# A change to a kernel

A Trainium2 kernel in raw Bass. Each change is traced through the code before it is run; then its result is given, and at the end why.

## The kernel

This version passes the check below. Parts that the changes do not touch are left out, as marked.

~~~python
from contextlib import ExitStack
import concourse.bass as bass
from concourse import mybir
F32 = mybir.dt.float32
F32R = mybir.dt.float32r
F16 = mybir.dt.float16
I32 = mybir.dt.int32
ALU = mybir.AluOpType
ACT = mybir.ActivationFunctionType
AX = mybir.AxisListType
RMAX = bass.bass_isa.ReduceOp.max
HEADS = 20
N_IP = 4
SEM_SCALE = 0.5
EPS = 1e-12
HG = 4
SUB = 4
TILE = 512
LN_PSCALE = 10.39720770839918
K_SCALE = 4.0
G_SCALE = 256.0
RSQRT_MAGIC = 1597463007.0
X_EARLY = 3
TINY = 1e-37
def xattn_kernel(nc, x, ctx_in, mask, W_q, W_k, W_v, W_kip, W_vip, W_out, b_out, out):
    B, S, C = x.shape
    T_ALL, E = ctx_in.shape[1:]
    T = T_ALL - N_IP
    DH = C // HEADS
    P = 128
    CC = C // P
    EC = E // P
    NI = S // TILE
    SLOTS = NI * CC
    GK = HG * T_ALL
    XW = T + N_IP + 1 + DH
    COL_G, COL_ONE, COL_V = T, T + N_IP, T + N_IP + 1
    SPLIT = P - T
    IPR = HEADS * N_IP
    HALF = C // 2
    SCALE = float(DH) ** -0.5
    kt_d = nc.dram_tensor("kt_d", (2, P, CC * B * T_ALL), F32, kind="Internal").ap()
    x_d = nc.dram_tensor("x_d", (B, 2, P, HEADS, XW), F16, kind="Internal").ap()
    vw_d = nc.dram_tensor("vw_d", (B, 2, IPR, C), F16, kind="Internal").ap()
    b_d = nc.dram_tensor("b_d", (2, C), F16, kind="Internal").ap()
    top = ExitStack()
    with top:
        def tensors(stack):
            def sb(name, shape, dt):
                return stack.enter_context(nc.sbuf_tensor(name, shape, dt))
            return sb
        sb = tensors(top)
        def psum(name, dt=F32, cols=512):
            return top.enter_context(nc.psum_tensor(name, [P, cols], dt))
        def sem(name):
            return top.enter_context(nc.semaphore(name))
        ps_S2 = psum("ps_S", cols=1024)
        ps_U2 = psum("ps_U", cols=1024)
        ps_S = [ps_S2[:, 0:512], ps_S2[:, 512:1024]]
# ... lines 60 to 65 left out
        def here():
            return (nc.sbuf_base + 31) // 32 * 32
        wq = [sb("wq_hi", [P, CC, C], F32R)]
        wq_lo_at = here()
        wq.append(sb("wq_lo", [P, CC, C], F32R))
        wo, wo_at = [], []
# ... lines 72 to 74 left out
        mask_sb = sb("mask_sb", [P, S // P], F32)
# ... lines 76 to 81 left out
        late0 = sb("x_in23", [P, 2 * SUB * C], F32)
# ... lines 83 to 90 left out
def prologue(nc, top, g):
    P, B, S, C, E, T, T_ALL, CC, EC = (g[k] for k in "P B S C E T T_ALL CC EC".split())
    XW, COL_G, COL_ONE, COL_V, IPR, HALF, DH, SPLIT = (
        g[k] for k in "XW COL_G COL_ONE COL_V IPR HALF DH SPLIT".split())
    ps_S, ps_U, ps_Q, ps_M, ps_O, ps_O2, ps_S2 = (g[k] for k in "ps_S ps_U ps_Q ps_M ps_O ps_O2 ps_S2".split())
    ident, wq, wo, mask_sb, inv_out, inv_eps, ip_unit = (
        g[k] for k in "ident wq wo mask_sb inv_out inv_eps ip_unit".split())
# ... lines 98 to 100 left out
    GI = HG * N_IP
    N16 = B * N_IP
    GROUPS, GW = 4, 32
    QUART = E // 4
    PASSES = ((0, 0), (0, 1), (1, 0))
    stack = ExitStack()
    with stack:
        def sb(name, shape, dt):
            return stack.enter_context(nc.sbuf_tensor(name, shape, dt))
        def sem(name):
            return stack.enter_context(nc.semaphore(name))
# ... lines 112 to 118 left out
        w_raw = sb("w_raw", [P, CC, C], F32)
        wk_hi = [nc.alloc_sbuf_tensor_at(f"wk_hi{k}", [P, EC, P], F32R, offset=at) for k, at in enumerate(g["wo_at"])]
        wv_hi = nc.alloc_sbuf_tensor_at("wv_hi", [P, EC, C], F32R, offset=g["late1_at"])
        TE, TP = T + 1, T_ALL + 1
        ctx_sum = nc.alloc_sbuf_tensor_at("ctx_sum", [P, EC, B, T_ALL], F32, offset=g["wq_lo_at"])
        ctxT = [sb("ctxT", [P, EC, B, TP], F32R),
                nc.alloc_sbuf_tensor_at("ctx_lo", [P, EC, B, TP], F32R, offset=g["x_in1_at"])]
        ipn = sb("ipn", [N16, E], F32)
        ipT = sb("ipT", [P, EC, GW], F32)
        parts = [sb(f"parts{k}", [P, C], F32) for k in range(2)]
        fold = sb("fold", [P, N16], F32)
        ss = sb("ss", [P, 32], F32)
        amax = sb("amax", [P, 24], F32)
# ... lines 132 to 135 left out
        kg_raw = sb("kg_raw", [T, B, T_ALL], F32)
        kg16 = sb("kg16", [T, B, 2, T_ALL + 1], F16)
        vip_bd = sb("vip_bd", [P, CC, B, HG, N_IP], F32)
        b_raw = sb("b_raw", [CC, P], F32)
# ... lines 140 to 145 left out
        ld_ip, ld_wkip, ld_wvip, ld_wq, ld_wo, ld_b, ld_mask = (
            sem(n) for n in "ld_ip ld_wkip ld_wvip ld_wq ld_wo ld_b ld_mask".split())
        ld_wv = [sem(f"ld_wv{m}") for m in range(CC)]
        w_hi_done, w_lo_done = sem("w_hi_done"), sem("w_lo_done")
        zeroed, made_ident, made_fold, bd_zero, ip_zero, kbd_zero, kbd_set, ip_ready, tr_ready, tr_hi, tr_lo = (
            sem(n) for n in "zeroed made_ident made_fold bd_zero ip_zero kbd_zero kbd_set ip_ready tr_ready tr_hi tr_lo".split())
        ipn_ready, ipt_ready, ctx_summed, ipt_read, kip_parts, kip_copied = (
            sem(n) for n in "ipn_ready ipt_ready ctx_summed ipt_read kip_parts kip_copied".split())
        k_ready, k_hi, k_lo, kg_ready, kg_read, kg16_hi, kg16_ready = (
            sem(n) for n in "k_ready k_hi k_lo kg_ready kg_read kg16_hi kg16_ready".split())
        vt_ready, vt_read, vt_max, v_ready, xg_hi, xg_lo, xv_hi, xv_lo = (
            sem(n) for n in "vt_ready vt_read vt_max v_ready xg_hi xg_lo xv_hi xv_lo".split())
        vip_parts, vip_copied, vipt_ready, vip_read, vw_ready, vw_hi, vw_lo = (
            sem(n) for n in "vip_parts vip_copied vipt_ready vip_read vw_ready vw_hi vw_lo".split())
        wq_hi, wq_lo, wo_hi, wo_lo, b_hi, b_lo = (sem(n) for n in "pwq_hi pwq_lo pwo_hi pwo_lo pb_hi pb_lo".split())
        dve, local_max, all_max, scaled, w_scaled, vw_scaled, kt_stored, stored, sq_ready = (
            sem(n) for n in "dve local_max all_max scaled w_scaled vw_scaled kt_stored stored sq_ready".split())
# ... lines 163 to 166 left out
        ps_parts = [ps_Q, ps_O2]
        VC = (CC - 1) * P
        with nc.Block() as block:
            @block.sync
            def _(sp):
# ... lines 172 to 175 left out
                    cols = slice(m * P, (m + 1) * P)
                    sp.dma_start(w_k[:, :, cols], g["W_k"][:, cols].rearrange("(c p) n -> p c n", p=P)).then_inc(ld_wk[m], 16)
                sp.dma_start(w_ip[:], g["W_kip"].rearrange("(c p) n -> p c n", p=P)).then_inc(ld_wkip, 16)
                sp.dma_start(w_raw[:], g["W_q"].rearrange("(c p) n -> p c n", p=P)).then_inc(ld_wq, 16)
                for m in range(CC):
                    cols = slice(m * P, (m + 1) * P)
                    sp.dma_start(w_v[:, :, cols], g["W_v"][:, cols].rearrange("(c p) n -> p c n", p=P)).then_inc(ld_wv[m], 16)
                sp.dma_start(b_raw[:], g["b_out"].rearrange("(a n) -> a n", a=CC)).then_inc(ld_b, 16)
                sp.dma_start(mask_sb[:], g["mask"].rearrange("(k p) -> p k", p=P),
                             allow_slow_non_contiguous=True).then_inc(ld_mask, 16)
                sp.wait_ge(kip_parts, 2)
                sp.dma_start(w_ip[:], g["W_vip"].rearrange("(c p) n -> p c n", p=P)).then_inc(ld_wvip, 16)
                sp.wait_ge(k_hi, CC + 1)
                sp.wait_ge(k_lo, CC + 1)
                for part in range(2):
                    sp.dma_start(kt_d[part].rearrange("p (c b t) -> p c b t", c=CC, b=B),
                                 kt[part][:].bitcast(F32)).then_inc(kt_stored, 16)
                sp.wait_ge(wq_hi, 1)
                sp.wait_ge(wq_lo, 1)
                sp.dma_start(w_raw[:], g["W_out"].rearrange("(c p) n -> p c n", p=P)).then_inc(ld_wo, 16)
                sp.wait_ge(kt_stored, 32)
                sp.wait_ge(kbd_set, 2 * HG)
                sp.dma_start(x_in0[:], g["x"][0, 0:TILE].rearrange("(s p) c -> p s c", p=P)).then_inc(x_loaded0, 16)
# ... lines 199 to 212 left out
            def _(pool):
                nc.gpsimd.memset(ident[:], 0.0).then_inc(zeroed, 1)
                pool.wait_ge(zeroed, 1)
                nc.gpsimd.affine_select(out=ident[:], in_=ident[:], compare_op=ALU.not_equal, fill=1.0, base=0,
                                        pattern=[[-1, P]], channel_multiplier=1).then_inc(made_ident, 1)
                nc.gpsimd.memset(ipT[:], 0.0).then_inc(ip_zero, 1)
                nc.gpsimd.memset(vip_bd[:], 0.0).then_inc(bd_zero, 1)
                nc.gpsimd.memset(kbd[:].bitcast(F32), 0.0).then_inc(kbd_zero, 1)
                pool.wait_ge(tr_hi, EC)
                pool.wait_ge(tr_lo, EC)
                nc.gpsimd.tensor_tensor(ctx_sum[:], ctxT[0][:, :, :, 0:T_ALL].bitcast(F32), ctxT[1][:, :, :, 0:T_ALL].bitcast(F32),
                                        ALU.add).then_inc(ctx_summed, 1)
                pool.wait_ge(local_max, 1)
                nc.gpsimd.partition_all_reduce(amax[:, 2:3], amax[:, 0:1], P, RMAX).then_inc(all_max, 1)
                pool.wait_ge(kbd_zero, 1)
                pool.wait_ge(k_hi, CC + 1)
                pool.wait_ge(k_lo, CC + 1)
                for part in range(2):
                    for h in range(HG):
                        r = slice(h * DH, (h + 1) * DH)
                        nc.gpsimd.tensor_copy(kbd[r, part, :, h * T_ALL:(h + 1) * T_ALL],
                                              kt[part][r, :, 0, :].bitcast(F32)).then_inc(kbd_set, 1)
                pool.wait_ge(kbd_set, 2 * HG)
                pool.wait_ge(kg16_ready, 1)
                for b in range(2):
                    nc.gpsimd.tensor_copy(xb[0][:, b, 1, :, 0:COL_V],
                                          kg16[:, b, 1, :].unsqueeze(1).to_broadcast([T, HEADS, COL_V])).then_inc(xg_lo, 1)
                for k, (total, own) in enumerate(((20, 17), (21, 18), (14, 13), (19, 16), (3, 1))):
                    pool.wait_ge(local_max, k + 2)
                    nc.gpsimd.partition_all_reduce(amax[:, total:total + 1], amax[:, own:own + 1], P, RMAX).then_inc(all_max, 1)
                pool.wait_ge(vt_ready, CC)
                for part, done in ((0, xg_hi), (1, xg_lo)):
                    for b in range(2, B):
# ... lines 246 to 248 left out
            def _(act):
                for b in range(B):
                    nc.scalar.dma_start(ipn[b * N_IP:(b + 1) * N_IP, :], ctx_in[b, T:T_ALL, :]).then_inc(ld_ip, 16)
                def key_weights(m):
                    act.wait_ge(ld_wk[m], 16)
                    nc.scalar.activation(wk_hi[m % 2][:], w_k[:, :, m * P:(m + 1) * P], ACT.Copy).then_inc(w_hi_done, 1)
                def value_weights(m):
                    act.wait_ge(ld_wv[m], 16)
                    nc.scalar.activation(wv_hi[:, :, m * P:(m + 1) * P], w_v[:, :, m * P:(m + 1) * P],
                                         ACT.Copy).then_inc(w_hi_done, 1)
# ... lines 259 to 267 left out
                for c in range(CC):
                    act.wait_ge(k_ready, c + 1)
                    nc.scalar.activation(kt[0][:, c, :, 0:T],
                                         ps_U[c % 2][:, 0:B * TE].rearrange("p (b t) -> p b t", b=B)[:, :, 0:T],
                                         ACT.Copy).then_inc(k_hi, 1)
                    if c + 2 < CC:
                        key_weights(c + 2)
                value_weights(0)
                act.wait_ge(kip_parts, 1)
                nc.scalar.activation(parts[0][:, 0:HALF], ps_parts[0][:, 0:HALF], ACT.Copy).then_inc(kip_copied, 1)
                act.wait_ge(ipt_ready, 1)
                act.wait_ge(ctx_summed, 1)
                nc.scalar.activation(ctx_sum[:, :, :, T:T_ALL],
                                     ps_M[:, 0:EC * N16].rearrange("p (c b n) -> p c b n", c=EC, b=B),
                                     ACT.Copy).then_inc(ipt_read, 1)
                act.wait_ge(k_ready, CC + 1)
                nc.scalar.activation(kt[0][:, :, :, T:T_ALL],
                                     ps_Q[:, 0:CC * N16].rearrange("p (c b n) -> p c b n", c=CC, b=B),
                                     ACT.Copy).then_inc(k_hi, 1)
                act.wait_ge(ld_wq, 16)
                nc.scalar.activation(wq[0][:], w_raw[:], ACT.Copy).then_inc(wq_hi, 1)
                for b in range(B):
                    act.wait_ge(kg_ready, b + 1)
                    nc.scalar.activation(kg_raw[:, b, :], ps_S[b % 2][0:T, 0:T_ALL], ACT.Copy).then_inc(kg_read, 1)
                    value_weights(b + 1)
                def value_columns(m):
                    act.wait_ge(vt_ready, m + 1)
                    nc.scalar.activation(vT[:, m, :].rearrange("p (b t) -> p b t", b=B),
                                         ps_vt[m % 2][:, 0:B * TE].rearrange("p (b t) -> p b t", b=B)[:, :, 0:T], ACT.Copy).then_inc(vt_read, 1)
                def gram_hi(b):
                    nc.scalar.activation(xb[b // 2][:, b % 2, 0, :, 0:COL_V],
                                         kg16[:, b, 0, :].unsqueeze(1).to_broadcast([T, HEADS, COL_V]),
                                         ACT.Copy).then_inc(xg_hi, 1)
                def value_words(n):
                    c, h = divmod(n, 2)
                    act.wait_ge(vw_ready, n + 1)
                    nc.scalar.activation(vw[0][:, c, h * HALF:(h + 1) * HALF], ps_vw[n % 4][0:B * GI, 0:HALF],
                                         ACT.Copy, scale=ss[0:B * GI, 12:13]).then_inc(vw_hi, 1)
                value_columns(0)
                act.wait_ge(kg16_ready, 1)
                gram_hi(0)
                gram_hi(1)
                value_columns(1)
                act.wait_ge(vip_parts, 1)
                nc.scalar.activation(parts[1][:, 0:HALF], ps_parts[0][:, 0:HALF], ACT.Copy).then_inc(vip_copied, 1)
                value_columns(2)
                act.wait_ge(w_scaled, 1)
                nc.scalar.activation(wo[0][:], w_raw[:], ACT.Copy, scale=ss[:, 11:12]).then_inc(wo_hi, 1)
                value_columns(3)
                act.wait_ge(vw_scaled, 1)
                for n in range(4):
                    value_words(n)
                nc.scalar.activation(b_sp[0][:], b_raw[:], ACT.Copy, scale=ss[0:CC, 12:13]).then_inc(b_hi, 1)
                value_columns(4)
                for n in range(4, 2 * CC):
                    value_words(n)
                act.wait_ge(v_ready, B)
                act.wait_ge(scaled, 1)
                for pair in range(B // 2):
                    nc.scalar.activation(xb[pair][:, :, 0, (CC - 1) * HG:HEADS, COL_V:XW],
                                         ps_Q[0:T, pair * 2 * P:(pair + 1) * 2 * P].rearrange("t (b h d) -> t b h d", b=2, d=DH),
                                         ACT.Copy, scale=ss[0:T, 10:11]).then_inc(xv_hi, 1)
                for b in range(B):
                    nc.scalar.activation(xb[b // 2][:, b % 2, 0, 0:(CC - 1) * HG, COL_V:XW],
# ... lines 332 to 334 left out
            def _(v):
                chain = [0]
                def link(ins):
                    chain[0] += 1
                    ins.then_inc(dve, 1)
                    v.wait_ge(dve, chain[0])
# ... lines 341 to 347 left out
                def weights_lo(low, one, high, m, n):
                    cols = slice(m * P, (m + 1) * P)
                    v.wait_ge(w_hi_done, n + 1)
                    nc.vector.tensor_tensor(low[:, :, cols], one[:, :, cols], high.bitcast(F32),
                                            ALU.subtract).then_inc(w_lo_done, 1)
                def key_weights(m):
                    weights_lo(wk_lo, w_k, wk_hi[m % 2][:], m, m)
                def value_weights(m):
                    weights_lo(wv_lo, w_v, wv_hi[:, :, m * P:(m + 1) * P], m, CC + m)
                def key_lo(c):
                    v.wait_ge(k_hi, c + 1)
                    nc.vector.tensor_tensor(kt[1][:, c, :, 0:T],
                                            ps_U[c % 2][:, 0:B * TE].rearrange("p (b t) -> p b t", b=B)[:, :, 0:T],
                                            kt[0][:, c, :, 0:T].bitcast(F32), ALU.subtract).then_inc(k_lo, 1)
# ... lines 362 to 374 left out
                def newton(times):
                    for _ in range(times):
                        link(nc.vector.tensor_tensor(t, y, y, ALU.mult))
                        link(nc.vector.scalar_tensor_tensor(out=t, in0=t, scalar=-0.5, in1=sq, op0=ALU.mult, op1=ALU.mult))
                        link(nc.vector.scalar_tensor_tensor(out=y, in0=t, scalar=1.5, in1=y, op0=ALU.add, op1=ALU.mult))
                def context_max(q):
                    link(nc.vector.tensor_reduce(amax[0:T_ALL, 4 + q:5 + q],
                                                 g["late0"][0:T_ALL, q * E:(q + 1) * E], AX.X, ALU.max,
                                                 apply_absolute_value=True))
# ... lines 384 to 410 left out
                link(nc.vector.tensor_scalar(inv_eps, ss[:, 4:5], 1.0 / (EPS * K_SCALE ** 0.5), None, ALU.mult))
                v.wait_ge(kip_parts, 2)
                nc.vector.tensor_copy(parts[0][:, HALF:C], ps_parts[1][:, 0:HALF]).then_inc(kip_copied, 1)
                v.wait_ge(k_hi, CC + 1)
                nc.vector.tensor_tensor(kt[1][:, :, :, T:T_ALL],
                                        ps_Q[:, 0:CC * N16].rearrange("p (c b n) -> p c b n", c=CC, b=B),
                                        kt[0][:, :, :, T:T_ALL].bitcast(F32), ALU.subtract).then_inc(k_lo, 1)
                value_weights(0)
                v.wait_ge(wq_hi, 1)
                v.wait_ge(kg_ready, B)
                nc.vector.tensor_tensor(wq[1][:], w_raw[:], wq[0][:].bitcast(F32), ALU.subtract).then_inc(wq_lo, 1)
                value_weights(1)
                v.wait_ge(kg_read, B)
                columns = ((0, T, ss[0:T, 8:9]), (T, T_ALL, ss[0:T, 9:10]))
                for c0, c1, sc in columns:
# ... lines 426 to 432 left out
                    link(last)
                nc.vector.memset(ss[:, 15:16], 0.0).then_inc(kg16_ready, 1)
                value_weights(2)
                value_weights(3)
                def value_max(m):
                    v.wait_ge(vt_read, m + 1)
                    nc.vector.tensor_reduce(amax[:, 8 + m:9 + m], vT[:, m, :], AX.X, ALU.max,
                                            apply_absolute_value=True).then_inc(vt_max, 1)
                def words_lo(n):
                    c, h = divmod(n, 2)
                    cols = slice(h * HALF, (h + 1) * HALF)
                    v.wait_ge(vw_hi, n + 1)
                    nc.vector.scalar_tensor_tensor(out=vw[1][:, c, cols], in0=ps_vw[n % 4][0:B * GI, 0:HALF],
                                                   scalar=ss[0:B * GI, 12:13], in1=vw[0][:, c, cols],
                                                   op0=ALU.mult, op1=ALU.subtract).then_inc(vw_lo, 1)
                value_max(0)
                value_weights(4)
                v.wait_ge(ld_b, 16)
                nc.vector.tensor_reduce(amax[0:CC, 17:18], b_raw[:], AX.X, ALU.max, apply_absolute_value=True).then_inc(local_max, 1)
                v.wait_ge(ld_mask, 16)
                nc.vector.tensor_reduce(amax[:, 18:19], mask_sb[:], AX.X, ALU.max, apply_absolute_value=True).then_inc(local_max, 1)
                v.wait_ge(ld_wo, 16)
                nc.vector.tensor_reduce(amax[:, 13:14], w_raw[:].rearrange("p c n -> p (c n)"), AX.X, ALU.max,
                                        apply_absolute_value=True).then_inc(local_max, 1)
                value_max(1)
                v.wait_ge(vip_parts, 2)
                nc.vector.tensor_copy(parts[1][:, HALF:C], ps_parts[1][:, 0:HALF]).then_inc(vip_copied, 1)
                v.wait_ge(all_max, 4)
                link(nc.vector.tensor_scalar(ss[:, 17:18], amax[:, 14:15], 1e-9, None, ALU.max))
                link(nc.vector.tensor_scalar(ss[:, 18:19], amax[:, 20:21], 1e-9, None, ALU.max))
# ... lines 463 to 467 left out
                link(nc.vector.reciprocal(ss[:, 23:24], ss[:, 19:20]))
                link(nc.vector.tensor_scalar(ss[:, 27:28], ss[:, 17:18], 4.0 * DH / 2 ** 14, None, ALU.mult))
                link(nc.vector.tensor_scalar(ss[:, 28:29], ss[:, 18:19], 2.0 / 2 ** 14, None, ALU.mult))
                v.wait_ge(vipt_ready, 1)
                nc.vector.tensor_reduce(amax[:, 16:17], ps_M[:, 0:CC * N16], AX.X, ALU.max,
                                        apply_absolute_value=True).then_inc(local_max, 1)
                v.wait_ge(bd_zero, 1)
                for j in range(HG):
# ... lines 476 to 484 left out
                nc.vector.reciprocal(ss[:, 12:13], ss[:, 18:19]).then_inc(vw_scaled, 1)
                v.wait_ge(vw_scaled, 1)
                link(nc.vector.tensor_scalar(ss[:, 24:25], ss[:, 23:24], ss[:, 12:13], ss[:, 17:18], ALU.mult, ALU.mult))
                value_max(2)
                v.wait_ge(wo_hi, 1)
                nc.vector.scalar_tensor_tensor(out=wo[1][:], in0=w_raw[:], scalar=ss[:, 11:12], in1=wo[0][:],
                                               op0=ALU.mult, op1=ALU.subtract).then_inc(wo_lo, 1)
                for n in range(4):
                    words_lo(n)
                value_max(3)
                v.wait_ge(b_hi, 1)
                nc.vector.scalar_tensor_tensor(out=b_sp[1][:], in0=b_raw[:], scalar=ss[0:CC, 12:13], in1=b_sp[0][:],
                                               op0=ALU.mult, op1=ALU.subtract).then_inc(b_lo, 1)
                value_max(4)
                v.wait_ge(vt_max, CC)
                nc.vector.tensor_reduce(amax[:, 1:2], amax[:, 8:8 + CC], AX.X, ALU.max).then_inc(local_max, 1)
                for n in range(4, 8):
                    words_lo(n)
                v.wait_ge(all_max, 6)
                link(nc.vector.tensor_scalar(ss[:, 5:6], amax[:, 3:4], 1e-9, None, ALU.max))
                link(nc.vector.tensor_scalar(ss[:, 5:6].bitcast(I32), ss[:, 5:6].bitcast(I32), 0x7F800000, None,
                                             ALU.bitwise_and))
                link(nc.vector.reciprocal(ss[:, 7:8], ss[:, 5:6]))
                nc.vector.tensor_scalar(ss[:, 10:11], ss[:, 7:8], float(2 ** 14), ss[:, 24:25], ALU.mult, ALU.min).then_inc(scaled, 1)
                for n in range(8, 2 * CC):
                    words_lo(n)
                for b in range(B):
                    v.wait_ge(xv_hi, B // 2)
# ... lines 513 to 530 left out
            def _(pe):
                def partial_sums(weights, done):
                    for h in range(2):
                        for c in range(EC):
                            r = slice(c % GROUPS * GW, c % GROUPS * GW + GW)
                            last = nc.tensor.matmul(ps_parts[h][r, 0:HALF], ipT[:, c], weights[:, c, h * HALF:(h + 1) * HALF],
                                                    start=c < GROUPS, stop=c >= EC - GROUPS)
                        last.then_inc(done, 1)
                def project(bank, high, low, n):
                    for a, part in PASSES:
                        pe.wait_ge(w_lo_done if a else w_hi_done, n + 1)
                        for c in range(EC):
                            last = nc.tensor.matmul(bank[:, 0:B * TE].rearrange("p (b t) -> p b t", b=B),
                                                    (low if a else high)[:, c], ctxT[part][:, c, :, 0:TE],
                                                    start=(a, part, c) == (0, 0, 0), stop=(a, c) == (1, EC - 1))
                    return last
                def values(m):
                    if m >= 2:
                        pe.wait_ge(vt_read, m - 1)
                    cols = slice(m * P, (m + 1) * P)
                    project(ps_vt[m % 2], wv_hi[:, :, cols], wv_lo[:, :, cols], CC + m).then_inc(vt_ready, 1)
                def value_words(n):
                    c, h = divmod(n, 2)
                    if n >= 4:
                        pe.wait_ge(vw_lo, n - 3)
                    nc.tensor.matmul(ps_vw[n % 4][0:B * GI, 0:HALF], vip_bd[:, c].rearrange("p b j n -> p (b j n)"),
                                     w_raw[:, c, h * HALF:(h + 1) * HALF], start=True, stop=True).then_inc(vw_ready, 1)
# ... lines 558 to 584 left out
                    last = nc.tensor.matmul(ps_Q[:, m * N16:(m + 1) * N16], parts[0][:, m * P:(m + 1) * P], fold[:],
                                            start=True, stop=True)
                last.then_inc(k_ready, 1)
                pe.wait_ge(ipt_read, 1)
                for b in range(B):
                    if b >= 2:
                        pe.wait_ge(kg_read, b - 1)
                    for c in range(EC):
                        last = nc.tensor.matmul(ps_S[b % 2][0:T, 0:T_ALL], ctx_sum[:, c, b, 0:T], ctx_sum[:, c, b, :],
                                                start=c == 0, stop=c == EC - 1)
                    last.then_inc(kg_ready, 1)
                pe.wait_ge(k_lo, CC)
                values(0)
                values(1)
                pe.wait_ge(k_lo, CC + 1)
                pe.wait_ge(ld_wvip, 16)
                partial_sums(w_ip, vip_parts)
                values(2)
                pe.wait_ge(vip_copied, 2)
                for m in range(CC):
                    last = nc.tensor.matmul(ps_M[:, m * N16:(m + 1) * N16], parts[1][:, m * P:(m + 1) * P], fold[:],
                                            start=True, stop=True)
                last.then_inc(vipt_ready, 1)
                values(3)
                pe.wait_ge(vip_read, HG)
                pe.wait_ge(kg_read, B)
                pe.wait_ge(ld_wo, 16)
                for n in range(4):
                    value_words(n)
                values(4)
                for n in range(4, 2 * CC):
                    value_words(n)
                pe.wait_ge(vt_read, CC)
                for b, one in enumerate(ps_vals):
# ... lines 619 to 631 left out
def main_loop(nc, top, g):
    P, B, S, C, T, T_ALL, CC = (g[k] for k in "P B S C T T_ALL CC".split())
    XW, COL_G, COL_ONE, COL_V, IPR, HALF, DH, SPLIT = (
        g[k] for k in "XW COL_G COL_ONE COL_V IPR HALF DH SPLIT".split())
    NI, SLOTS, GK, SCALE = (g[k] for k in "NI SLOTS GK SCALE".split())
    ps_S2, ps_U2, ps_Q, ps_M = (g[k] for k in "ps_S2 ps_U2 ps_Q ps_M".split())
    ident, wq, wo, mask_sb, inv_out, inv_eps, ip_unit = (
        g[k] for k in "ident wq wo mask_sb inv_out inv_eps ip_unit".split())
    kt_d, x_d, vw_d, b_d, x, out, kbd, xb = (g[k] for k in "kt_d x_d vw_d b_d x out kbd xb".split())
    kt_d = kt_d.rearrange("k p (c b t) -> p k c b t", c=CC, b=B)
    TILES, ALL_SLOTS, PAIRS = NI * B, SLOTS * B, 2 * SLOTS * B
    STEPS = 2 * CC
    OUTS = 2 * SUB
    X_RING, XT_RING, AT_RING, P_RING, SIP_RING, PH_RING, PT_RING = NI, 8, 10, 3, 3, 2, 2
    VW_RING = IT_RING = 2
    LU = 2
    PASSES = ((0, 0), (0, 1), (1, 0))
    STACK = (P, 2 * T - SPLIT)
    LO_B = T - SPLIT
    NH = SUB * HG
    Q_MMS = [(c, a, m) for c in range(CC) for a, m in PASSES]
    Q_PARTS = (Q_MMS[:7], Q_MMS[7:])
    IP_LO = P - IPR
    IP_STACK = (P, IPR - IP_LO + IPR + 2)
    O_MMS = [(k, a, m) for k in range(CC) for a, m in PASSES] + [(CC, tile, tile) for tile in range(2)]
    O_PIECES = (O_MMS[:6], O_MMS[6:12], O_MMS[12:])
    END_PARTS = (O_MMS[:6], O_MMS[6:12], O_MMS[12:15], O_MMS[15:])
    def sb(name, shape, dt):
        return top.enter_context(nc.sbuf_tensor(name, shape, dt))
    def sem(name):
        return top.enter_context(nc.semaphore(name))
# ... lines 663 to 713 left out
    FIRST, LAST = -4, PAIRS + 8
    XT_AT = {-10: 0, -9: 1, -8: 2, -3: 3, -2: 4}
    OUT_AT = {6: ((0, 0), (0, 1)), 7: ((0, 2), (1, 0)), 8: ((1, 1), (1, 2)), 9: ((2, 0), (2, 1), (2, 2)),
              10: ((3, 0), (3, 1)), 11: ((3, 2), (4, 0)), 12: ((4, 1), (4, 2)), 13: ((5, 0), (5, 1), (5, 2)),
              14: ((6, 0), (6, 1), (6, 2)), 15: ((7, 0), (7, 1), (7, 2))}
    OUT_FROM = min(OUT_AT)
    END_AT = {0: ((0, 0), (1, 0)), 1: ((2, 0), (3, 0)), 2: ((0, 1), (1, 1)), 3: ((2, 1), (3, 1)),
              4: ((4, 0), (4, 1)), 5: ((5, 0), (5, 1)),
              6: ((6, 0), (6, 1), (7, 0), (7, 1), *((half, part) for part in (2, 3) for half in range(OUTS)))}
    ENDS = PAIRS + max(END_AT)
    STORE_AT = {10: 0, 13: 1, 15: 2, 17: 3}
    LOAD_AT = (-19, -16, -14, -12)
    IP_AT = 5
    VW_AT = 8
    def pair_of(p):
        return p if 0 <= p < PAIRS else None
    def slot_of(n):
        return n // 2 if n % 2 == 0 and 0 <= n // 2 < ALL_SLOTS else None
    def q_at(p):
        part = (p + 1) % 2
        m = slot_of(p + 3 - part)
        return None if m is None else (m, part)
    def x_at(p):
        if p == FIRST:
            return [(0, c) for c in range(CC)]
        return [(j, c) for at, c in XT_AT.items() for j in range(1, TILES) if STEPS * j + at == p]
    def x_bank(j, c):
        return ps_M if j else g["x_bank0"][c]
    def out_at(p):
        i, at = divmod(p - OUT_FROM, STEPS)
        return [(i - 1, half, piece) for half, piece in OUT_AT[at + OUT_FROM]] if 0 <= i - 1 < TILES - 1 else []
    def ip_at(p):
        i, at = divmod(p - IP_AT, STEPS)
        return i - 1 if at == 0 and 0 <= i - 1 < TILES else None
    def ring(sems, n):
        return sems[n % len(sems)], 16 * (n // len(sems) + 1)
    def rows(dram, i):
        return dram[i // NI].rearrange("(i s p) c -> i p s c", s=SUB, p=P)[i % NI]
    with nc.Block() as block:
# ... lines 753 to 759 left out
            def store_output(i, q):
                sp.wait_ge(o_added, OUTS * i + 2 * q + 2)
                sp.dma_start(rows(out, i)[:, q], x_in[i % X_RING][:, q, :]).then_inc(x_stored[i % X_RING], 16)
            def store_outputs(p):
                for i in range(TILES - 1):
                    if p - STEPS * (i + 1) in STORE_AT:
                        store_output(i, STORE_AT[p - STEPS * (i + 1)])
# ... lines 767 to 902 left out
        def _(pool):
# ... lines 904 to 908 left out
            NEWTON = 3
            LINKS = 4 * NEWTON - 1
# ... lines 911 to 966 left out
            def lo_part(dst, src, hi, hi_done, n, signal):
                v.wait_ge(hi_done, n)
                nc.vector.tensor_tensor(dst, src, hi.bitcast(F32), ALU.subtract).then_inc(signal, 1)
            def f_link(m, k):
                v.wait_ge(f_step, 4 * m + k)
# ... lines 972 to 1099 left out
                            last = nc.tensor.matmul(g["ps_S"][j][:, 0:GK], qT[slot % 2][a][:, q * P:(q + 1) * P],
                                                    kbd[:, m, slot % CC, :], start=(a, m) == PASSES[0],
                                                    stop=(a, m) == PASSES[-1])
# ... lines 1103 to 1183 left out
_INS = ["x", "ctx_2048", "fside_S_0", "L0_xattn_W_q", "L0_xattn_W_k", "L0_xattn_W_v", "L0_xattn_W_k_ip",
        "L0_xattn_W_v_ip", "L0_xattn_W_out", "L0_xattn_b_out"]
def kernel(**inputs):
# ... lines 1187 to 1192 left out
    for name in _INS:
        a = _np.ascontiguousarray(inputs[name])
        arrays[f"in_{name}_dram"] = a
        args.append(nc.dram_tensor(f"in_{name}_dram", a.shape, _mybir.dt.from_np(a.dtype), kind="ExternalInput").ap())
    args.append(nc.dram_tensor("out_0_dram", inputs["x"].shape, _mybir.dt.float32, kind="ExternalOutput").ap())
# ... lines 1198 to 1201 left out
~~~

## The check

Each version is built for the chip and then run in the instruction-level simulator with its race detector on. The run must end, and the outputs must be finite and agree with the reference within bounds. A version can fail by a data race, a semaphore race, a deadlock, NaN or inf, wrong values, a read of memory that it has not written, or a refusal by the build. The simulator fills memory that was never written with NaN and refuses most reads of bytes that still belong to an earlier tile.

## Change 1, to the kernel above

~~~diff
--- before.py
+++ after.py
@@ -120,7 +120,8 @@
         wk_hi = [nc.alloc_sbuf_tensor_at(f"wk_hi{k}", [P, EC, P], F32R, offset=at) for k, at in enumerate(g["wo_at"])]
         wv_hi = nc.alloc_sbuf_tensor_at("wv_hi", [P, EC, C], F32R, offset=g["late1_at"])
         TE, TP = T + 1, T_ALL + 1
-        ctx_sum = nc.alloc_sbuf_tensor_at("ctx_sum", [P, EC, B, T_ALL], F32, offset=g["wq_lo_at"])
+        ctx_sum = g["late0"][:, 0:EC * B * T_ALL].rearrange("p (c b t) -> p c b t", c=EC, b=B)
+        w_q = nc.alloc_sbuf_tensor_at("w_q", [P, CC, C], F32, offset=g["wq_lo_at"])
         ctxT = [sb("ctxT", [P, EC, B, TP], F32R),
                 nc.alloc_sbuf_tensor_at("ctx_lo", [P, EC, B, TP], F32R, offset=g["x_in1_at"])]
         ipn = sb("ipn", [N16, E], F32)
@@ -176,13 +177,14 @@
                     cols = slice(m * P, (m + 1) * P)
                     sp.dma_start(w_k[:, :, cols], g["W_k"][:, cols].rearrange("(c p) n -> p c n", p=P)).then_inc(ld_wk[m], 16)
                 sp.dma_start(w_ip[:], g["W_kip"].rearrange("(c p) n -> p c n", p=P)).then_inc(ld_wkip, 16)
-                sp.dma_start(w_raw[:], g["W_q"].rearrange("(c p) n -> p c n", p=P)).then_inc(ld_wq, 16)
+                sp.dma_start(w_q[:], g["W_q"].rearrange("(c p) n -> p c n", p=P)).then_inc(ld_wq, 16)
                 for m in range(CC):
                     cols = slice(m * P, (m + 1) * P)
                     sp.dma_start(w_v[:, :, cols], g["W_v"][:, cols].rearrange("(c p) n -> p c n", p=P)).then_inc(ld_wv[m], 16)
                 sp.dma_start(b_raw[:], g["b_out"].rearrange("(a n) -> a n", a=CC)).then_inc(ld_b, 16)
                 sp.dma_start(mask_sb[:], g["mask"].rearrange("(k p) -> p k", p=P),
                              allow_slow_non_contiguous=True).then_inc(ld_mask, 16)
+                sp.dma_start(w_raw[:], g["W_out"].rearrange("(c p) n -> p c n", p=P)).then_inc(ld_wo, 16)
                 sp.wait_ge(kip_parts, 2)
                 sp.dma_start(w_ip[:], g["W_vip"].rearrange("(c p) n -> p c n", p=P)).then_inc(ld_wvip, 16)
                 sp.wait_ge(k_hi, CC + 1)
@@ -190,9 +192,6 @@
                 for part in range(2):
                     sp.dma_start(kt_d[part].rearrange("p (c b t) -> p c b t", c=CC, b=B),
                                  kt[part][:].bitcast(F32)).then_inc(kt_stored, 16)
-                sp.wait_ge(wq_hi, 1)
-                sp.wait_ge(wq_lo, 1)
-                sp.dma_start(w_raw[:], g["W_out"].rearrange("(c p) n -> p c n", p=P)).then_inc(ld_wo, 16)
                 sp.wait_ge(kt_stored, 32)
                 sp.wait_ge(kbd_set, 2 * HG)
                 sp.dma_start(x_in0[:], g["x"][0, 0:TILE].rearrange("(s p) c -> p s c", p=P)).then_inc(x_loaded0, 16)
@@ -218,12 +217,12 @@
                 nc.gpsimd.memset(ipT[:], 0.0).then_inc(ip_zero, 1)
                 nc.gpsimd.memset(vip_bd[:], 0.0).then_inc(bd_zero, 1)
                 nc.gpsimd.memset(kbd[:].bitcast(F32), 0.0).then_inc(kbd_zero, 1)
+                pool.wait_ge(local_max, 1)
+                nc.gpsimd.partition_all_reduce(amax[:, 2:3], amax[:, 0:1], P, RMAX).then_inc(all_max, 1)
                 pool.wait_ge(tr_hi, EC)
                 pool.wait_ge(tr_lo, EC)
-                nc.gpsimd.tensor_tensor(ctx_sum[:], ctxT[0][:, :, :, 0:T_ALL].bitcast(F32), ctxT[1][:, :, :, 0:T_ALL].bitcast(F32),
+                nc.gpsimd.tensor_tensor(ctx_sum, ctxT[0][:, :, :, 0:T_ALL].bitcast(F32), ctxT[1][:, :, :, 0:T_ALL].bitcast(F32),
                                         ALU.add).then_inc(ctx_summed, 1)
-                pool.wait_ge(local_max, 1)
-                nc.gpsimd.partition_all_reduce(amax[:, 2:3], amax[:, 0:1], P, RMAX).then_inc(all_max, 1)
                 pool.wait_ge(kbd_zero, 1)
                 pool.wait_ge(k_hi, CC + 1)
                 pool.wait_ge(k_lo, CC + 1)
@@ -232,14 +231,20 @@
                         r = slice(h * DH, (h + 1) * DH)
                         nc.gpsimd.tensor_copy(kbd[r, part, :, h * T_ALL:(h + 1) * T_ALL],
                                               kt[part][r, :, 0, :].bitcast(F32)).then_inc(kbd_set, 1)
+                def all_reduce(k, total, own):
+                    pool.wait_ge(local_max, k + 2)
+                    nc.gpsimd.partition_all_reduce(amax[:, total:total + 1], amax[:, own:own + 1], P, RMAX).then_inc(all_max, 1)
                 pool.wait_ge(kbd_set, 2 * HG)
+                all_reduce(0, 20, 17)
+                all_reduce(1, 21, 18)
+                all_reduce(2, 14, 13)
                 pool.wait_ge(kg16_ready, 1)
                 for b in range(2):
                     nc.gpsimd.tensor_copy(xb[0][:, b, 1, :, 0:COL_V],
                                           kg16[:, b, 1, :].unsqueeze(1).to_broadcast([T, HEADS, COL_V])).then_inc(xg_lo, 1)
-                for k, (total, own) in enumerate(((20, 17), (21, 18), (14, 13), (19, 16), (3, 1))):
-                    pool.wait_ge(local_max, k + 2)
-                    nc.gpsimd.partition_all_reduce(amax[:, total:total + 1], amax[:, own:own + 1], P, RMAX).then_inc(all_max, 1)
+                pool.wait_ge(xg_lo, 2)
+                all_reduce(3, 19, 16)
+                all_reduce(4, 3, 1)
                 pool.wait_ge(vt_ready, CC)
                 for part, done in ((0, xg_hi), (1, xg_lo)):
                     for b in range(2, B):
@@ -272,9 +277,13 @@
                                          ACT.Copy).then_inc(k_hi, 1)
                     if c + 2 < CC:
                         key_weights(c + 2)
+                    if c == CC - 2:
+                        act.wait_ge(ld_wq, 16)
+                        nc.scalar.activation(wq[0][:], w_q[:], ACT.Copy).then_inc(wq_hi, 1)
                 value_weights(0)
                 act.wait_ge(kip_parts, 1)
                 nc.scalar.activation(parts[0][:, 0:HALF], ps_parts[0][:, 0:HALF], ACT.Copy).then_inc(kip_copied, 1)
+                value_weights(1)
                 act.wait_ge(ipt_ready, 1)
                 act.wait_ge(ctx_summed, 1)
                 nc.scalar.activation(ctx_sum[:, :, :, T:T_ALL],
@@ -284,12 +293,6 @@
                 nc.scalar.activation(kt[0][:, :, :, T:T_ALL],
                                      ps_Q[:, 0:CC * N16].rearrange("p (c b n) -> p c b n", c=CC, b=B),
                                      ACT.Copy).then_inc(k_hi, 1)
-                act.wait_ge(ld_wq, 16)
-                nc.scalar.activation(wq[0][:], w_raw[:], ACT.Copy).then_inc(wq_hi, 1)
-                for b in range(B):
-                    act.wait_ge(kg_ready, b + 1)
-                    nc.scalar.activation(kg_raw[:, b, :], ps_S[b % 2][0:T, 0:T_ALL], ACT.Copy).then_inc(kg_read, 1)
-                    value_weights(b + 1)
                 def value_columns(m):
                     act.wait_ge(vt_ready, m + 1)
                     nc.scalar.activation(vT[:, m, :].rearrange("p (b t) -> p b t", b=B),
@@ -303,22 +306,27 @@
                     act.wait_ge(vw_ready, n + 1)
                     nc.scalar.activation(vw[0][:, c, h * HALF:(h + 1) * HALF], ps_vw[n % 4][0:B * GI, 0:HALF],
                                          ACT.Copy, scale=ss[0:B * GI, 12:13]).then_inc(vw_hi, 1)
+                value_weights(2)
                 value_columns(0)
+                for b in range(B):
+                    act.wait_ge(kg_ready, b + 1)
+                    nc.scalar.activation(kg_raw[:, b, :], ps_S[b % 2][0:T, 0:T_ALL], ACT.Copy).then_inc(kg_read, 1)
+                    if b + 3 < CC:
+                        value_weights(b + 3)
                 act.wait_ge(kg16_ready, 1)
                 gram_hi(0)
                 gram_hi(1)
                 value_columns(1)
                 act.wait_ge(vip_parts, 1)
                 nc.scalar.activation(parts[1][:, 0:HALF], ps_parts[0][:, 0:HALF], ACT.Copy).then_inc(vip_copied, 1)
-                value_columns(2)
                 act.wait_ge(w_scaled, 1)
                 nc.scalar.activation(wo[0][:], w_raw[:], ACT.Copy, scale=ss[:, 11:12]).then_inc(wo_hi, 1)
-                value_columns(3)
+                for m in range(2, CC):
+                    value_columns(m)
                 act.wait_ge(vw_scaled, 1)
                 for n in range(4):
                     value_words(n)
                 nc.scalar.activation(b_sp[0][:], b_raw[:], ACT.Copy, scale=ss[0:CC, 12:13]).then_inc(b_hi, 1)
-                value_columns(4)
                 for n in range(4, 2 * CC):
                     value_words(n)
                 act.wait_ge(v_ready, B)
@@ -411,15 +419,21 @@
                 link(nc.vector.tensor_scalar(inv_eps, ss[:, 4:5], 1.0 / (EPS * K_SCALE ** 0.5), None, ALU.mult))
                 v.wait_ge(kip_parts, 2)
                 nc.vector.tensor_copy(parts[0][:, HALF:C], ps_parts[1][:, 0:HALF]).then_inc(kip_copied, 1)
+                value_weights(0)
                 v.wait_ge(k_hi, CC + 1)
                 nc.vector.tensor_tensor(kt[1][:, :, :, T:T_ALL],
                                         ps_Q[:, 0:CC * N16].rearrange("p (c b n) -> p c b n", c=CC, b=B),
                                         kt[0][:, :, :, T:T_ALL].bitcast(F32), ALU.subtract).then_inc(k_lo, 1)
-                value_weights(0)
+                value_weights(1)
                 v.wait_ge(wq_hi, 1)
-                v.wait_ge(kg_ready, B)
-                nc.vector.tensor_tensor(wq[1][:], w_raw[:], wq[0][:].bitcast(F32), ALU.subtract).then_inc(wq_lo, 1)
-                value_weights(1)
+                nc.vector.tensor_tensor(wq[1][:], w_q[:], wq[0][:].bitcast(F32), ALU.subtract).then_inc(wq_lo, 1)
+                v.wait_ge(ld_b, 16)
+                nc.vector.tensor_reduce(amax[0:CC, 17:18], b_raw[:], AX.X, ALU.max, apply_absolute_value=True).then_inc(local_max, 1)
+                v.wait_ge(ld_mask, 16)
+                nc.vector.tensor_reduce(amax[:, 18:19], mask_sb[:], AX.X, ALU.max, apply_absolute_value=True).then_inc(local_max, 1)
+                v.wait_ge(ld_wo, 16)
+                nc.vector.tensor_reduce(amax[:, 13:14], w_raw[:].rearrange("p c n -> p (c n)"), AX.X, ALU.max,
+                                        apply_absolute_value=True).then_inc(local_max, 1)
                 v.wait_ge(kg_read, B)
                 columns = ((0, T, ss[0:T, 8:9]), (T, T_ALL, ss[0:T, 9:10]))
                 for c0, c1, sc in columns:
@@ -433,7 +447,6 @@
                     link(last)
                 nc.vector.memset(ss[:, 15:16], 0.0).then_inc(kg16_ready, 1)
                 value_weights(2)
-                value_weights(3)
                 def value_max(m):
                     v.wait_ge(vt_read, m + 1)
                     nc.vector.tensor_reduce(amax[:, 8 + m:9 + m], vT[:, m, :], AX.X, ALU.max,
@@ -446,17 +459,6 @@
                                                    scalar=ss[0:B * GI, 12:13], in1=vw[0][:, c, cols],
                                                    op0=ALU.mult, op1=ALU.subtract).then_inc(vw_lo, 1)
                 value_max(0)
-                value_weights(4)
-                v.wait_ge(ld_b, 16)
-                nc.vector.tensor_reduce(amax[0:CC, 17:18], b_raw[:], AX.X, ALU.max, apply_absolute_value=True).then_inc(local_max, 1)
-                v.wait_ge(ld_mask, 16)
-                nc.vector.tensor_reduce(amax[:, 18:19], mask_sb[:], AX.X, ALU.max, apply_absolute_value=True).then_inc(local_max, 1)
-                v.wait_ge(ld_wo, 16)
-                nc.vector.tensor_reduce(amax[:, 13:14], w_raw[:].rearrange("p c n -> p (c n)"), AX.X, ALU.max,
-                                        apply_absolute_value=True).then_inc(local_max, 1)
-                value_max(1)
-                v.wait_ge(vip_parts, 2)
-                nc.vector.tensor_copy(parts[1][:, HALF:C], ps_parts[1][:, 0:HALF]).then_inc(vip_copied, 1)
                 v.wait_ge(all_max, 4)
                 link(nc.vector.tensor_scalar(ss[:, 17:18], amax[:, 14:15], 1e-9, None, ALU.max))
                 link(nc.vector.tensor_scalar(ss[:, 18:19], amax[:, 20:21], 1e-9, None, ALU.max))
@@ -468,6 +470,15 @@
                 link(nc.vector.reciprocal(ss[:, 23:24], ss[:, 19:20]))
                 link(nc.vector.tensor_scalar(ss[:, 27:28], ss[:, 17:18], 4.0 * DH / 2 ** 14, None, ALU.mult))
                 link(nc.vector.tensor_scalar(ss[:, 28:29], ss[:, 18:19], 2.0 / 2 ** 14, None, ALU.mult))
+                value_weights(3)
+                value_weights(4)
+                value_max(1)
+                v.wait_ge(vip_parts, 2)
+                nc.vector.tensor_copy(parts[1][:, HALF:C], ps_parts[1][:, 0:HALF]).then_inc(vip_copied, 1)
+                v.wait_ge(wo_hi, 1)
+                nc.vector.scalar_tensor_tensor(out=wo[1][:], in0=w_raw[:], scalar=ss[:, 11:12], in1=wo[0][:],
+                                               op0=ALU.mult, op1=ALU.subtract).then_inc(wo_lo, 1)
+                value_max(2)
                 v.wait_ge(vipt_ready, 1)
                 nc.vector.tensor_reduce(amax[:, 16:17], ps_M[:, 0:CC * N16], AX.X, ALU.max,
                                         apply_absolute_value=True).then_inc(local_max, 1)
@@ -485,28 +496,22 @@
                 nc.vector.reciprocal(ss[:, 12:13], ss[:, 18:19]).then_inc(vw_scaled, 1)
                 v.wait_ge(vw_scaled, 1)
                 link(nc.vector.tensor_scalar(ss[:, 24:25], ss[:, 23:24], ss[:, 12:13], ss[:, 17:18], ALU.mult, ALU.mult))
-                value_max(2)
-                v.wait_ge(wo_hi, 1)
-                nc.vector.scalar_tensor_tensor(out=wo[1][:], in0=w_raw[:], scalar=ss[:, 11:12], in1=wo[0][:],
-                                               op0=ALU.mult, op1=ALU.subtract).then_inc(wo_lo, 1)
+                value_max(3)
+                value_max(4)
+                v.wait_ge(vt_max, CC)
+                nc.vector.tensor_reduce(amax[:, 1:2], amax[:, 8:8 + CC], AX.X, ALU.max).then_inc(local_max, 1)
                 for n in range(4):
                     words_lo(n)
-                value_max(3)
                 v.wait_ge(b_hi, 1)
                 nc.vector.scalar_tensor_tensor(out=b_sp[1][:], in0=b_raw[:], scalar=ss[0:CC, 12:13], in1=b_sp[0][:],
                                                op0=ALU.mult, op1=ALU.subtract).then_inc(b_lo, 1)
-                value_max(4)
-                v.wait_ge(vt_max, CC)
-                nc.vector.tensor_reduce(amax[:, 1:2], amax[:, 8:8 + CC], AX.X, ALU.max).then_inc(local_max, 1)
-                for n in range(4, 8):
-                    words_lo(n)
                 v.wait_ge(all_max, 6)
                 link(nc.vector.tensor_scalar(ss[:, 5:6], amax[:, 3:4], 1e-9, None, ALU.max))
                 link(nc.vector.tensor_scalar(ss[:, 5:6].bitcast(I32), ss[:, 5:6].bitcast(I32), 0x7F800000, None,
                                              ALU.bitwise_and))
                 link(nc.vector.reciprocal(ss[:, 7:8], ss[:, 5:6]))
                 nc.vector.tensor_scalar(ss[:, 10:11], ss[:, 7:8], float(2 ** 14), ss[:, 24:25], ALU.mult, ALU.min).then_inc(scaled, 1)
-                for n in range(8, 2 * CC):
+                for n in range(4, 2 * CC):
                     words_lo(n)
                 for b in range(B):
                     v.wait_ge(xv_hi, B // 2)
@@ -585,6 +590,8 @@
                     last = nc.tensor.matmul(ps_Q[:, m * N16:(m + 1) * N16], parts[0][:, m * P:(m + 1) * P], fold[:],
                                             start=True, stop=True)
                 last.then_inc(k_ready, 1)
+                pe.wait_ge(k_lo, CC)
+                values(0)
                 pe.wait_ge(ipt_read, 1)
                 for b in range(B):
                     if b >= 2:
@@ -593,8 +600,6 @@
                         last = nc.tensor.matmul(ps_S[b % 2][0:T, 0:T_ALL], ctx_sum[:, c, b, 0:T], ctx_sum[:, c, b, :],
                                                 start=c == 0, stop=c == EC - 1)
                     last.then_inc(kg_ready, 1)
-                pe.wait_ge(k_lo, CC)
-                values(0)
                 values(1)
                 pe.wait_ge(k_lo, CC + 1)
                 pe.wait_ge(ld_wvip, 16)
@@ -606,13 +611,11 @@
                                             start=True, stop=True)
                 last.then_inc(vipt_ready, 1)
                 values(3)
+                values(4)
                 pe.wait_ge(vip_read, HG)
                 pe.wait_ge(kg_read, B)
                 pe.wait_ge(ld_wo, 16)
-                for n in range(4):
-                    value_words(n)
-                values(4)
-                for n in range(4, 2 * CC):
+                for n in range(2 * CC):
                     value_words(n)
                 pe.wait_ge(vt_read, CC)
                 for b, one in enumerate(ps_vals):
~~~

### Trace

1. The diff, hunk by hunk.
- Allocation: `ctx_sum` becomes a view of `late0[:, 0:EC*B*T_ALL]`. A new F32 `w_q` sits at `wq_lo_at`, on the bytes of `wq[1]`.
- Sync: W_q loads into `w_q` (`ld_wq`). W_out loads early into `w_raw` (`ld_wo`), and the waits on `wq_hi` and `wq_lo` go.
- GpSimd: the first all-reduce (`local_max` 1) moves before the `ctx_sum` add. Three all-reduces move before `kg16_ready`, two follow a new `xg_lo` 2 wait.
- Scalar: the `wq[0]` copy moves into the key loop at `c == CC - 2`. `value_weights(1)`, `value_weights(2)` and `value_columns(0)` move before the `kg_ready` loop. That loop now issues `value_weights(b + 3)`. Columns 2 to 4 are grouped after `wo_hi`.
- Vector: `value_weights(0)` and `(1)` move earlier. `wq[1]` is formed from `w_q` without the `kg_ready` wait. Three `local_max` reductions move before `kg_read`. `value_weights(2)` stays after `v.wait_ge(kg_read, B)`. Weights 3 and 4, `value_max`, `wo_lo` and `words_lo` are reordered.
- Tensor: `values(0)` moves before the `ps_S` Gram loop. `values(4)` moves before all `value_words`.

2. Sizes. `value_columns(4)` is the last column and `HG * DH` fills 128 partitions, so CC = 5, DH = 32, C = 640. The input name gives E = 2048, EC = 16. The old loop `value_weights(b + 1)` covered weights 1 to 4, so B = 4. `late0` has 2*4*640 = 5120 columns, while `context_max` reads `late0[0:T_ALL, q*E:(q+1)*E]`, which fits q = 0 and 1.

3. Does the new `ctx_sum` view fit inside `late0`? T_ALL is set by the input shape, which is not printed. `TE = T + 1` with `B * TE` at most 512 and `SPLIT = P - T` fit T = 77, T_ALL = 81, the usual text length plus `N_IP`. That gives 16*4*81 = 5184 columns against 5120, an excess of 64. With T at 76 or less, the view fits. A cross-check: the old `ctx_sum` at `wq_lo_at` needed 20736 bytes while `wq_lo` holds 5*640*4 = 12800, so it ran over into the next tensor.

4. The sizes of step 2 are tested again against the constants. `IPR = HEADS * N_IP` = 80, and `amax[:, 8:8 + CC]` ends at 13, where `amax[:, 13:14]` begins, which confirms CC = 5. So 5120 columns stands. If T is 77, the slice `0:5184` is out of range. Whether the slice is refused or clamped, `rearrange` with c = 16, b = 4 then decides the outcome: 5120/64 = 80 columns, against an 81-wide input. Either would be a refusal at build. T is not printed, so this stays conditional. `LO_B = T - SPLIT` needs T above 64, and the second entry of `STACK = (P, 2*T - SPLIT)` stays within P only for T up to 85, so these two lines allow 65 to 85.

5. The order of `w_hi_done` increments on Scalar. Keys give 1 to 5. Values then run 0, 1, 2, then 3 (b = 0) and 4 (b = 1); b = 2 gives 5 < 5, false. Counts 6 to 10 match `weights_lo(..., CC + m)`, which waits for `CC + m + 1`. Vector issues value lows in order 0 to 4, so `w_lo_done` 6 to 10 also match.

6. Can Tensor finish `values(0)` before the Gram loop? `project` with n = 5 needs `w_hi_done` 6 and `w_lo_done` 6. Scalar's `value_weights(0)` needs only `ld_wv[0]`. Vector's follows `kip_parts` 2, which precedes the fold matmuls. Both arrive, and `vt_ready` becomes 1. Scalar's `value_columns(0)` then passes and it enters the `kg_ready` loop.

7. The Gram loop. Tensor waits `ipt_read` 1, which needs `ctx_summed`. GpSimd now waits `local_max` 1 first; its producer lies in the left-out Vector lines 384 to 410, ahead of the printed `kip_parts` wait. Trip b = 0 writes `ps_S[0]`, `kg_ready` 1. Trip b = 1 gives 2. Trip b = 2 waits `kg_read` 1, and b = 3 waits `kg_read` 2. Scalar reads b = 0, waits `ld_wv[3]` only, reads b = 1, and so on up to `kg_read` 4. No cycle forms in the printed lines. Whether `ps_vt[0]` shares a bank with `ps_S` is defined in left-out lines.

8. Tensor after the loop. `values(1)` needs `w_lo_done` 7, issued before `kg_read`. `values(2)` needs `vt_read` 1 and `w_lo_done` 8; Vector issues `value_weights(2)` after `kg16_ready`, which needs `wq_hi` 1, the loads `ld_b`, `ld_mask` and `ld_wo`, and `kg_read` 4. Then `vip_copied` 2: Scalar's copy follows `value_columns(1)` and `vip_parts` 1. Vector's follows `all_max` 4, weights 3 and 4 (`w_hi_done` 10, reached) and `value_max(1)`. `all_max` 4 needs `kbd_set` 8 (`k_lo` 6) and `local_max` 4, all earlier on Vector.

9. The later chain. Vector waits `wo_hi`; Scalar needs `w_scaled`, presumably in lines 463 to 467, left out. `value_max(2)` needs `vt_read` 3: Scalar reaches `value_columns(2)` after `wo_hi`, with `vt_ready` 3 done. `values(3)` waits `vt_read` 2 and `values(4)` waits `vt_read` 3. Scalar's columns 3 and 4 precede its `vw_scaled` wait, and Vector reaches `vw_scaled` needing `vipt_ready`, `bd_zero` and `all_max` 5. `value_words(4)` waits `vw_lo` 1, which follows `value_max(4)`; Scalar has passed column 4 by then. The waits all resolve.

10. The alias `w_q` and `wq[1]`. Vector reads `w_q` and writes the same bytes as `wq[1]`, exactly in place, after `v.wait_ge(wq_hi, 1)`. That wait covers Scalar's read and, through `act.wait_ge(ld_wq, 16)`, the DMA. Closed by that line.

11. The early W_out load into `w_raw`. No printed line touches `w_raw` earlier now. Vector and Tensor wait `ld_wo` 16. Scalar waits `w_scaled`, downstream of the reduction that waited `ld_wo`.

12. `ctx_sum` over `late0`, which holds the raw context. The transposes are finished by `tr_hi` and `tr_lo` reaching EC. The `context_max` reads precede `local_max` 1, now waited first on GpSimd. Other readers of `late0` lie in left-out lines. The `wq[0]` write moves earlier, into the key loop; whether `w_k` or another tensor aliases `wq_hi` is set in lines 112 to 118, left out.

13. A correction to step 2. `context_max` covers B batches of 2048 columns, and `late0` holds only two of them, so the rest sits in another tensor. This leaves the width of 5120 unchanged and the question of step 4 open.

14. Weighing. The semaphore chains close in steps 5 to 11, so a deadlock is not expected. Step 4 is met first, at build and on every schedule, if T_ALL exceeds 80. The shape constants suit T = 77, giving 5184 columns against 5120. Below it rank possible races through unseen aliases of `ps_vt` and `late0`. The forecast is a refusal at build over the `ctx_sum` view.

Verdict before the run: the build refuses it (chance of passing: 7 in 100).

### Result

The version passed the check. It also gave the right result on a Trainium2 chip.

## Why change 1 passed

A near version failed with a data race:

~~~text
RaceCondition: Serialization hazard (Pool instruction with Q7 core 0 reading SBUF partitions 32-47 then Pool instruction with Q7 core 2 reading SBUF partitions 32-47): the earlier instruction is Pool instruction #20 and engine Pool is only synchronized with Pool instructions through #14 when the current instruction issues; two Q7 cores both reading, or both writing, the same 16 SBUF partitions at the same time can corrupt data and hang the Pool engine (seen on trn2 hardware). Make the Pool engine wait for the earlier instruction's completion before it issues the current one.
Earlier instruction:
[cut]
~~~

From that version to this one:

~~~diff
--- before.py
+++ after.py
@@ -235,12 +235,13 @@
                     pool.wait_ge(local_max, k + 2)
                     nc.gpsimd.partition_all_reduce(amax[:, total:total + 1], amax[:, own:own + 1], P, RMAX).then_inc(all_max, 1)
+                pool.wait_ge(kbd_set, 2 * HG)
                 all_reduce(0, 20, 17)
                 all_reduce(1, 21, 18)
                 all_reduce(2, 14, 13)
-                pool.wait_ge(kbd_set, 2 * HG)
                 pool.wait_ge(kg16_ready, 1)
                 for b in range(2):
                     nc.gpsimd.tensor_copy(xb[0][:, b, 1, :, 0:COL_V],
                                           kg16[:, b, 1, :].unsqueeze(1).to_broadcast([T, HEADS, COL_V])).then_inc(xg_lo, 1)
+                pool.wait_ge(xg_lo, 2)
                 all_reduce(3, 19, 16)
                 all_reduce(4, 3, 1)
~~~

The new view needs `EC * B * T_ALL` columns of `late0`, which has `2 * SUB * C` = 5120. The old `ctx_sum` of the same shape sat at `wq_lo_at`, on a slot of `CC * C` = 3200 fp32. `wo_at` likely comes next and holds the live `wk_hi`, so the product is likely at most 3200. The exact E is not printed.

The easiest place to break was GpSimd, where three all-reduces moved up behind the eight `kbd` copies. The message states the rule: two Pool instructions in which different Q7 cores read the same 16 partitions need a completion wait. `pool.wait_ge(kbd_set, 2 * HG)` before `all_reduce(0, 20, 17)` supplies it. The near version placed it after the three all-reduces. The message does not print the pair. It is likely the `h = 1` copy, reading `kt[part][r, :, 0, :]` from partition 32, and the first all-reduce. The old kernel had the same wait ahead of its five looped all-reduces.

On trn2 this has been seen to corrupt data and hang the engine, as the message says; the near version was not run on a chip. Dropping only `pool.wait_ge(xg_lo, 2)` is not run; the old kernel passed without it.

The trace in hindsight. Step 2 went wrong: "The input name gives E = 2048, EC = 16." E was read from the name `ctx_2048` and never tested. Step 3 met the contradiction, 20736 bytes on a 12800-byte slot, and accepted it: "so it ran over into the next tensor". That tensor is likely `wo`, where `wk_hi` is in use, and the GpSimd add waits only on `tr_hi` and `tr_lo`. A passing kernel would hardly overrun there.

Step 13 explained away a second sign. `context_max` reads `late0` alone and writes `amax` columns `4 + q`, of which 4 to 7 lie below `8 + m`. Four batches in 5120 columns suggest E at most 1280. So 5184, "fits q = 0 and 1" and step 4's 80 columns rest on an unsupported EC.

Step 8 names `kbd_set` 8 only as something `all_max` 4 needs. No step asked which GpSimd instructions that wait keeps apart, so the hazard beside the moved all-reduces went unexamined.

To carry over. When a tensor moves to a new alias and the input shape is not printed, bound its size from the slot it held in the passing code, and drop a size taken from a name once it contradicts that slot.
